# A change to a kernel

A Trainium2 kernel in raw Bass. Each change is traced through the code before it is run; then its result is given, and at the end why.

## The inputs

From the reference program:

~~~python
kernel_name = 'mk_gnn_preln_d1_gnn_r8_89997f'
_drawn_inputs = setup_inputs
def setup_inputs(seed: int=0):
    np.random.seed(seed)
    _w = jnp.asarray
    def _rec_inputs():
        import jax
        import jax.numpy as jnp
        _gk = jax.random.key(seed)
        x = -0.0009044 + 1 * jax.random.normal(jax.random.fold_in(_gk, 1), (12500, 32), jnp.float32)
        _s = jax.random.randint(jax.random.fold_in(_gk, 2), (200000,), 0, 12500, jnp.int32)
        _d = jax.random.randint(jax.random.fold_in(_gk, 3), (200000,), 0, 12500, jnp.int32)
        _loop = jnp.arange(12500, dtype=jnp.int32)
        src = jnp.concatenate([_s, _d, _loop])
        dst = jnp.concatenate([_d, _s, _loop])
        _o = jnp.argsort(dst, stable=True)
        src = src[_o]
        dst = dst[_o]
        edge_attr_32 = 0.000196303 + 1.00016 * jax.random.normal(jax.random.fold_in(_gk, 11), (412500, 32), jnp.float32)
        return (x, src, dst, edge_attr_32)
    x, src, dst, edge_attr_32 = _rec_inputs()
    def _L0_gnn_setup():
        import jax, jax.numpy as jnp
        import numpy as np
        N_NODES = 6250
        N_EDGES = 100000
        X_DIM = 32
        E_DIM = 32
        HID = 64
        OUT = 32
        key = jax.random.key(seed)
        ks = jax.random.split(key, 6)
        x = jax.random.normal(ks[0], (N_NODES, X_DIM), dtype=jnp.float32)
        edge_index = jax.random.randint(ks[1], (2, N_EDGES), 0, N_NODES, dtype=jnp.int64)
        edge_attr = jax.random.normal(ks[2], (N_EDGES, E_DIM), dtype=jnp.float32)
        in_dim = 2 * X_DIM + E_DIM
        W1 = jax.random.normal(ks[3], (in_dim, HID), dtype=jnp.float32) * (1.0 / np.sqrt(in_dim))
        b1 = jnp.zeros((HID,), dtype=jnp.float32)
        W2 = jax.random.normal(ks[4], (HID, OUT), dtype=jnp.float32) * (1.0 / np.sqrt(HID))
        b2 = jnp.zeros((OUT,), dtype=jnp.float32)
        return {'x': x, 'edge_index': edge_index, 'edge_attr': edge_attr, 'W1': W1, 'b1': b1, 'W2': W2, 'b2': b2}
    _L0_gnn_all = _L0_gnn_setup()
    _L0_gnn_in = {k: v for k, v in _L0_gnn_all.items() if k in ('W1', 'b1', 'W2', 'b2')}
    del _L0_gnn_all
    return {'x': x, 'src': src, 'dst': dst, 'edge_attr_32': edge_attr_32, 'L0_gnn_W1': _L0_gnn_in['W1'], 'L0_gnn_b1': _L0_gnn_in['b1'], 'L0_gnn_W2': _L0_gnn_in['W2'], 'L0_gnn_b2': _L0_gnn_in['b2']}
def setup_inputs(seed=0):
    import zlib
    import numpy as np
    out = dict(_drawn_inputs(seed))
    spreads = {'L0_gnn_b1': (0.0, 0.1), 'L0_gnn_b2': (0.0, 0.1)}
    factors = {}
    for name, (base, spread) in spreads.items():
        noise = np.random.default_rng([zlib.crc32(name.encode()), seed]).standard_normal(out[name].shape)
        drawn = base * np.exp(spread * noise) if base else spread * noise
        out[name] = jnp.asarray(drawn.astype(out[name].dtype))
    for name, factor in factors.items():
        out[name] = (out[name] * factor).astype(out[name].dtype)
    return out
~~~

## The kernel

This version passes the check below. Parts that the changes do not touch are left out, as marked.

~~~python
from contextlib import ExitStack
# ... lines 2 to 7 stand in the diff
ALU = mybir.AluOpType
ACT = mybir.ActivationFunctionType
AX = mybir.AxisListType
P = 128
Q = 4
COLS = 8
CE = P * COLS
RING = 8
# ... lines 16 to 21 stand in the diff
EPS = 1e-5
def gnn_layer(nc, x, src, dst, edge_attr, W1, b1, W2, b2, out):
    N, D = x.shape
    E = src.shape[0]
    HID = W1.shape[1]
    C = -(-E // CE)
    LAST = E - CE
    T = -(-N // P)
    TAIL = N - (T - 1) * P
# ... lines 31 to 36 stand in the diff
    assert FULLP < P
    h_dram = nc.dram_tensor("h_rows", (N, D), F32, kind="Internal").ap()
    term_dram = nc.dram_tensor("term_rows", (NP_ROWS, HID), F32, kind="Internal").ap()
# ... lines 40 to 45 stand in the diff
    with ctx:
        def sb(name, shape, dt=F32):
            return ctx.enter_context(nc.sbuf_tensor(name, shape, dt))
        def pb(name, shape=(P, 4 * P)):
            return ctx.enter_context(nc.psum_tensor(name, list(shape), F32))
        def sem(name):
# ... lines 52 to 59 stand in the diff
        idx_ring = sb("idx_ring", [P, RING, COLS], I32)
        loc_ring = sb("loc_ring", [P, RING, ANY], BF16)
        keep_ring = sb("keep_ring", [P, RING, 2 * P], BF16)
        end_ring = sb("end_ring", [P, RING, COLS], BF16)
        term_ring = sb("term_ring", [P, RING, P])
        edge_hot = sb("edge_hot", [P, 2, 2, 2 * P])
        end_hot = sb("end_hot", [P, 2, COLS, WIN])
        feat_t = sb("feat_t", [P, 2, 4 * P])
# ... lines 68 to 81 stand in the diff
        b1_col = sb("b1_col", [P, 1])
        b2_col = sb("b2_col", [P, 1])
        wrong = sb("wrong", [P, NB + 2])
        places = sb("places", [P, 2, NB])
        worst = sb("worst", [P, 1])
        flag_f = sb("flag_f", [1, 1])
        flag = sb("flag", [1, 1], I32)
        any_idx = sb("any_idx", [P, 2, Q], I32)
        mean = sb("mean", [P, T])
        var = sb("var", [P, T])
# ... lines 92 to 97 stand in the diff
        term_stage = best[:, 0:T * HID].rearrange("p (t k) -> p t k", k=HID)
# ... lines 99 to 105 stand in the diff
        ps_val = pb("ps_val")
        ps_biased = pb("ps_biased")
# ... lines 108 to 110 left out
        ps_spare = pb("ps_spare")
        val_sums = ps_val[:, 0:2 * P]
        biased = ps_biased[:, 0:2 * P]
# ... lines 114 to 119 stand in the diff
        PIECES = [(0, FULLP // 16 * 16), (FULLP // 16 * 16, FULLP)]
        s_names = """const_ready root_ready blocks_ready attr_set w_in row_pad pads dst_in firsts_in x_win_in
# ... lines 122 to 127 stand in the diff
            any_in any_gather_begun any_turned any_t_ready any_hid_sum any_hid_ready
            any_val_sum any_val_ready any_begun any_zero any_done any_all_done"""
        S = {n: sem(n) for n in s_names.split()}
        s_gather = [sem(f"gathered{r}") for r in range(RING)]
# ... lines 132 to 137 stand in the diff
        s_staged_out = [sem(f"stage_out{n}") for n in range(2)]
        s_ht_turned, s_ht_out, s_term_made, s_term_out = (
            [sem(f"{n}{par}") for par in range(2)]
# ... lines 141 to 143 left out
        part = Q * -(-TG // 4)
        h_parts = [(a, min(a + part, T)) for a in range(0, T, part)]
        out_parts = [(a, min(a + OUT_PART, T)) for a in range(0, T, OUT_PART)]
# ... lines 147 to 153 stand in the diff
        def later(i, n):
            return not known(i) or n > 0
        def steps(eng, step, after={}):
            for v in range(PRE):
                step(0, v)
                if v in after:
                    after[v]()
# ... lines 161 to 166 stand in the diff
            any_step(E // ANY, E - ANY)
        def even_dmas(dma, dram, tile, to_dram, t0, t1, done):
# ... lines 169 to 178 left out
        def win_dmas(dma, dram, tile, to_dram, t0, t1, done):
            full = min(t1, T - 1)
            d = dram[t0 * P:full * P, :].rearrange("(t p) d -> p t d", p=P)
            s_ = tile[:, t0:full, :]
            (dma(d, s_) if to_dram else dma(s_, d)).then_inc(done, 16)
            if t1 == T:
                d = dram[(T - 1) * P:N, :]
                s_ = tile[0:TAIL, T - 1, :]
                (dma(d, s_) if to_dram else dma(s_, d)).then_inc(done, 16)
# ... lines 188 to 205 left out
        def _(sp):
            for n, (a, z) in enumerate(halves):
                even_dmas(sp.dma_start, x, x_even, False, a, z, s_x[n])
            sp.dma_start(x_even[FULLP:FULLP + 1, REST:T, :],
                         x[0:T - REST, :].rearrange("(p t) d -> p t d", p=1)).then_inc(s_x[1], 16)
            def load_idx(at, slot):
                sp.dma_start(idx_ring[:, slot, :].rearrange("p (b q) -> p b q", b=2),
# ... lines 213 to 218 stand in the diff
                             loc_dram[bass.ds(s, 1), :].rearrange("a (r e) -> (a r) e", r=2).unsqueeze(1)
                             .broadcast_to([2, WIN, ANY])).then_inc(s_aux[slot], 16)
                for b in range(2):
                    sp.dma_start(term_ring[HID * b:HID * b + HID, slot, HID * b:HID * b + HID],
                                 term_dram[bass.ds(first, WIN), :]).then_inc(s_aux[slot], 16)
                sp.dma_start(keep_ring[:, slot, :],
                             keep_dram[bass.ds(s, 1), :].rearrange("a (q c) -> (a q) c", q=Q).unsqueeze(1)
                             .broadcast_to([Q, D, 2 * P])).then_inc(s_aux[slot], 16)
                sp.dma_start(end_ring[:, slot, :], end_dram[bass.ds(s, 1), :].rearrange("a (p k) -> (a p) k", p=P)
# ... lines 228 to 242 stand in the diff
            sp.dma_start(firsts[:, C - 1:C],
                         dst[LAST:LAST + 1].rearrange("(a c) -> a c", a=1)).then_inc(S["firsts_in"], 16)
            for n, (a, z) in enumerate(halves):
# ... lines 246 to 252 stand in the diff
                r = rows_of(b)
                sp.wait_ge(S["keep_staged"], b + 1)
                sp.dma_start(keep_dram[b * P:b * P + r, :],
                             keep_stage[0:r, b % 2, :, :].rearrange("p q c -> p (q c)")).then_inc(s_staged_out[b % 2], 16)
                sp.wait_ge(S["end_staged"], b + 1)
# ... lines 258 to 264 stand in the diff
                sp.wait_ge(s_term_out[0], (groups + 1) // 2)
# ... lines 266 to 273 stand in the diff
                sp.wait_ge(s_staged_out[n], 48 * ((NB + 1 - n) // 2))
            sp.wait_ge(S["term_stored"], 16 * (1 + len(h_parts)))
            for s in range(RING - LAG):
                load_aux(s, s)
            def step(s, slot, at):
                sp.wait_ge(S["feat_turned"], s - (RING - 1))
                load_idx(at, slot)
# ... lines 281 to 298 stand in the diff
                def any_step(c, at):
                    sp.wait_ge(S["any_done"], c + 1)
                    sp.dma_start(feat[:, 0, 0:Q, D:2 * D],
# ... lines 302 to 314 left out
        def _(pool):
            nc.gpsimd.memset(ident[:], 0.0).then_inc(S["const_ready"], 1)
            pool.wait_ge(S["const_ready"], 1)
            nc.gpsimd.affine_select(out=ident[:], in_=ident[:], compare_op=ALU.not_equal, fill=1.0, base=0,
# ... lines 319 to 324 stand in the diff
                    k = HID * a + D * z
                    pool.dma_start(w1_blk[k:k + D, HID * a:HID * a + HID], W1[row:row + D, :]).then_inc(S["w_in"], 16)
                pool.dma_start(w2_blk[HID * a:HID * a + HID, D * a:D * a + D], W2).then_inc(S["w_in"], 16)
# ... lines 328 to 333 stand in the diff
            def step(i, v):
                slot = v % RING
# ... lines 336 to 345 stand in the diff
                def any_step(c, at):
# ... lines 347 to 356 left out
        def _(pe):
            pe.wait_ge(S["const_ready"], 2)
            pe.wait_ge(S["w_in"], 16 * NBD)
            def turn_h(g):
                for n, (a, z) in enumerate(h_parts):
                    if a == Q * g:
                        pe.wait_ge(s_hwin[n], 32 if z == T else 16)
# ... lines 364 to 369 left out
            for g in range(TG):
# ... lines 371 to 373 left out
                pe.matmul(ps_made[g % 2][:, 2 * P:4 * P], turned_h[g % 2][:, g // 2 % 2, :],
                          w1_dst[:].rearrange("p t k -> p (t k)"), start=True, stop=True
                          ).then_inc(s_term_made[g % 2], 1)
                if g + 2 < TG:
# ... lines 378 to 384 stand in the diff
                for c in range(4):
                    to = 2 * P * (c % 2) + P * (c // 2)
                    mm = pe.transpose(ps_feat[:, to:to + P],
                                      feat[:, slot, 2 * c:2 * c + 2, :].rearrange("p a k -> p (a k)"), ident[:])
                mm.then_inc(S["feat_turned"], 1)
            def first_layer(i, v):
                slot, two = v % RING, v % 2
                pe.wait_ge(S["feat_t_ready"], i * RING + v + 1)
# ... lines 393 to 398 stand in the diff
                          start=False, stop=True, skip_group_check=True).then_inc(S["hid_sum"], 1)
            def second_layer(i, v):
# ... lines 401 to 404 left out
                for r in range(2):
                    mm = pe.matmul(val_sums[HID * r:HID * r + HID, :], w2_blk[:],
                                   hidden[:, two, r, :, :].rearrange("p b n -> p (b n)"), start=True, stop=True,
                                   skip_group_check=True)
                mm.then_inc(S["val_sum"], 1)
            def turn_ends(i, v):
# ... lines 411 to 414 left out
                for b in range(2):
                    mm = pe.transpose(ps_ends[:, P * b:P * b + P], running[:, two, b, :], ident[:])
                mm.then_inc(S["ends_turned"], 1)
            def pick_ends(i, v):
# ... lines 419 to 423 left out
                for b in range(2):
                    mm = pe.matmul(ps_pick, ends[:, two, b, :],
# ... lines 426 to 447 stand in the diff
            pick_ends(0, C - 2)
            turn_ends(0, C - 1)
            pick_ends(0, C - 1)
            pe.wait_ge(S["flag_ready"], 1)
            with pe.If(pe.value_load(flag[0:1, 0:1], min_val=0, max_val=1)):
                def any_step(c, at):
# ... lines 454 to 458 left out
                    pe.transpose(ps_ends[:, 0:P], ends[:, 0, 0, :], ident[:]).then_inc(S["any_turned"], 1)
                    pe.wait_ge(S["any_t_ready"], c * 2 + 2)
                    for k in range(2):
                        pe.matmul(ps_hid[:, P * k:P * k + P], w1_blk[:], feat_t[:, 0, P * k:P * k + P],
                                  start=True, stop=False, skip_group_check=True)
                        mm = pe.matmul(ps_hid[:, P * k:P * k + P],
# ... lines 465 to 468 left out
                    for k in range(2):
                        mm = pe.matmul(val_sums[HID * k:HID * k + HID, 0:P], w2_blk[:],
# ... lines 471 to 475 left out
            for g in range(TG):
# ... lines 477 to 479 left out
                for t in range(Q * g, min(Q * g + Q, T)):
                    mm = pe.transpose(bank[:, P * (t % Q):P * (t % Q) + P], best[:, P * t:P * t + P], ident[:])
                mm.then_inc(S["fin_turned"], 1)
        @block.scalar
        def _(act):
# ... lines 485 to 503 left out
            for b in range(NB):
# ... lines 505 to 507 left out
                for half in range(2):
                    mm = nc.scalar.activation(
                        loc_stage[0:r, b % 2, :].rearrange("r (a c b p) -> r b p c a", a=2, b=2, c=2)[:, half, :, :, :],
                        dst_rows[0:r, b, ANY * half:ANY * half + ANY].rearrange("r (p c a) -> r p c a", c=2, a=2),
# ... lines 512 to 517 stand in the diff
                load_attr((v + AHEAD) * CE, v % AHEAD)
            def rectify(i, v):
# ... lines 520 to 526 left out
            def take_features(i, v, at):
                act.wait_ge(S["feat_turned"], i * RING + v + 1)
                nc.scalar.copy(feat_t[:, v % 2, :], ps_feat[:]).then_inc(S["feat_t_ready"], 1)
# ... lines 530 to 539 left out
            def step(i, v, at):
# ... lines 541 to 552 left out
            turns = (C - lead) // RING - 2
# ... lines 554 to 566 left out
            with act.If(act.value_load(flag[0:1, 0:1], min_val=0, max_val=1)):
                def any_step(c, at):
                    act.wait_ge(S["any_turned"], c + 1)
                    nc.scalar.copy(feat_t[:, 0, 0:2 * P], ps_feat[:, 0:2 * P]).then_inc(S["any_t_ready"], 1)
                    nc.scalar.copy(running[:, 0, 0, :], ps_ends[:, 0:P]).then_inc(S["any_t_ready"], 1)
# ... lines 572 to 579 left out
        def _(dve):
            nc.vector.memset(root_first[:], 1.0).then_inc(S["root_ready"], 1)
            nc.vector.memset(w1_blk[:], 0.0).then_inc(S["blocks_ready"], 1)
# ... lines 583 to 591 stand in the diff
            n = 0
            for i, (a, z) in enumerate(halves):
                dve.wait_ge(s_x[i], PER_HALF[i] + 16 * i)
                nc.vector.reduce_sum(mean[0:NPART, a:z], x_even[0:NPART, a:z, :], AX.X).then_inc(S["norm_step"], 1)
                dve.wait_ge(S["norm_step"], n + 1)
                nc.vector.tensor_scalar(mean[0:NPART, a:z], mean[0:NPART, a:z], 1.0 / D, None,
                                        ALU.mult).then_inc(S["norm_step"], 1)
                dve.wait_ge(S["norm_step"], n + 2)
                nc.vector.tensor_tensor(cent[0:NPART, a:z, :], x_even[0:NPART, a:z, :],
                                        mean[0:NPART, a:z].unsqueeze(2).broadcast_to([NPART, z - a, D]),
                                        ALU.subtract).then_inc(S["cent_done"], 1)
# ... lines 603 to 608 left out
            nc.vector.tensor_scalar(var[0:NPART, :], var[0:NPART, :], 1.0 / D, EPS, ALU.mult,
                                    ALU.add).then_inc(S["var_ready"], 1)
# ... lines 611 to 613 left out
            for a, z in halves:
                nc.vector.scalar_tensor_tensor(out=h_even[0:NPART, a:z, :], in0=cent[0:NPART, a:z, :],
# ... lines 616 to 621 stand in the diff
            nc.vector.tensor_scalar(base[:, 1, :], base[:, 0, :], -1.0, None, ALU.mult).then_inc(S["base_step"], 1)
            nc.vector.tensor_scalar(base[:, 2, :], base[:, 0, :], 1.0, None, ALU.subtract).then_inc(S["base_step"], 1)
            for n in range(2):
                nc.vector.memset(is_end[n][:, CE - Q:CE], 1.0).then_inc(S["stage_pad"], 1)
            dve.wait_ge(S["base_step"], 3)
            dve.wait_ge(S["stage_pad"], 2)
            for b in range(NB):
# ... lines 629 to 645 left out
                for half in range(2):
                    lo = ANY * half
                    mm = nc.vector.scalar_tensor_tensor(
# ... lines 649 to 652 left out
                mm.then_inc(S["end_staged"], 1)
            nc.vector.tensor_reduce(places[:, 0, :], dst_rows[:, :, 0:Q], AX.X, ALU.min).then_inc(S["check_step"], 1)
# ... lines 655 to 657 left out
            nc.vector.tensor_tensor(places[:, 0, :], base[:, 0, :], places[:, 0, :],
                                    ALU.subtract).then_inc(S["check_step"], 1)
            nc.vector.tensor_tensor(places[:, 1, :], places[:, 1, :], base[:, 0, :],
                                    ALU.subtract).then_inc(S["check_step"], 1)
            dve.wait_ge(S["check_step"], 4)
            nc.vector.tensor_scalar(places[:, 1, :], places[:, 1, :], WIN - 1.0, None,
                                    ALU.subtract).then_inc(S["check_step"], 1)
            dve.wait_ge(S["check_step"], 5)
# ... lines 666 to 678 stand in the diff
                                             keep_ring[:, v % RING, :], biased, 0.0, ALU.mult,
                                             ALU.max).then_inc(S["run_ready"], 1)
            def place_edges(i, v):
# ... lines 682 to 684 left out
                nc.vector.tensor_scalar(edge_hot[:, v % 2, :, :].rearrange("p b c -> p (b c)"),
                                        loc_ring[:, v % RING, :], place[:, 0:1], None,
                                        ALU.is_equal).then_inc(S["edge_hot_ready"], 1)
            def place_ends(i, v):
                if later(i, v - 1):
                    dve.wait_ge(S["pick_ready"], i * RING + v - 1)
                nc.vector.tensor_tensor(end_hot[:, v % 2, :, :], iota_view,
                                        end_ring[:, v % RING, :].unsqueeze(2).broadcast_to([P, COLS, WIN]),
                                        ALU.is_equal).then_inc(S["end_hot_ready"], 1)
            def keep_best(i, v):
                at = dve.value_load(firsts[0:1, bass.ds(i * RING + v, 1)], min_val=0, max_val=N - 1)
# ... lines 696 to 699 left out
                    dve.wait_ge(S["best_zero"], 1)
                for q in range(Q):
# ... lines 702 to 715 stand in the diff
            def check():
                dve.wait_ge(S["flag_turned"], 1)
# ... lines 718 to 724 stand in the diff
            place_ends(0, C - 1)
            keep_best(0, C - 2)
            scan(0, C - 1)
            keep_best(0, C - 1)
            dve.wait_ge(S["best_done"], C)
            dve.wait_ge(S["flag_ready"], 1)
            with dve.If(dve.value_load(flag[0:1, 0:1], min_val=0, max_val=1)):
                nc.vector.memset(best[:], 0.0).then_inc(S["any_zero"], 1)
                dve.wait_ge(S["any_zero"], 1)
                dve.sem_inc(S["any_done"], 1)
                def any_step(c, at_):
# ... lines 736 to 738 left out
                    with dve.Fori(0, P) as p:
                        for q in range(Q):
                            at = dve.value_load(any_dst[0:1, bass.ds(p * Q + q, 1)], min_val=0, max_val=N - 1)
# ... lines 742 to 747 left out
            dve.wait_ge(S["x_win_in"], 32)
            n = 0
            for i, (a, z) in enumerate(out_parts):
# ... lines 751 to 758 left out
                nc.vector.tensor_tensor(result[:, a:z, :], result[:, a:z, :], h_win[:, a:z, :],
                                        ALU.max).then_inc(S["fin_step"], 1)
# ... lines 761 to 769 stand in the diff
    import numpy as np
# ... lines 771 to 784 left out
~~~

## The check

Each version is built for the chip and then run in the instruction-level simulator with its race detector on. The run must end, and the outputs must be finite and agree with the reference within bounds. A version can fail by a data race, a semaphore race, a deadlock, NaN or inf, wrong values, a read of memory that it has not written, or a refusal by the build. The simulator fills memory that was never written with NaN and refuses most reads of bytes that still belong to an earlier tile. The race detector takes semaphore waits and drains, with what follows from them, as order. Queue order serves between TensorE's matmuls and transposes, except in the row-tile case below; on another engine it does not order a compute instruction's write after an earlier compute instruction's read, whatever the distance. It also counts as data races, when nothing orders them, two engines on one PSUM bank and 32-partition quadrant, reads included; two matmuls from different row tiles of one tiling mode into one bank and quadrant; and two Pool instructions in which different Q7 cores both read or both write the same 16 partitions, the cores being counted from each operand's start partition. A wait on an engine's compute instruction covers its earlier compute instructions. Most reads of SBUF or PSUM bytes last written under another tensor's name are refused, padding included.

## Change 1, to the kernel above

~~~diff
--- before.py
+++ after.py
@@ -2,6 +2,8 @@
 import concourse.bass as bass
 from concourse import mybir
 F32 = mybir.dt.float32
+F32R = mybir.dt.float32r
+F16 = mybir.dt.float16
 BF16 = mybir.dt.bfloat16
 I32 = mybir.dt.int32
 U32 = mybir.dt.uint32
@@ -16,6 +18,9 @@
 PRE = 3
 LAG = 2
 AHEAD = 4
+MIX = P
+GROUP = 8
+KEYS = 4
 WIN = 64
 ANY = P * Q
 OUT_PART = 28
@@ -31,6 +36,10 @@
     TG = -(-T // Q)
     NB = -(-C // P)
     NP_ROWS = T * P + WIN
+    BATCHES = (C - PRE) // 2
+    CLASSES = -(-T // GROUP)
+    ONE_TILE = T - GROUP * (CLASSES - 1) <= Q
+    assert ONE_TILE
     assert D == 32 and HID == 64 and W2.shape[1] == D and (C - PRE) % RING == 0
     FULLP = N // T
     REST = N - FULLP * T
@@ -40,6 +49,7 @@
     loc_dram = nc.dram_tensor("loc_rows", (C, CE), BF16, kind="Internal").ap()
     keep_dram = nc.dram_tensor("keep_rows", (C, CE), BF16, kind="Internal").ap()
     end_dram = nc.dram_tensor("end_rows", (C, CE), BF16, kind="Internal").ap()
+    key_dram = nc.dram_tensor("key_rows", (PRE + 2 * BATCHES + 2, 2 * MIX), F16, kind="Internal").ap()
     def rows_of(b):
         return min(P, C - b * P)
     ctx = ExitStack()
@@ -52,8 +62,10 @@
             return ctx.enter_context(nc.semaphore(name))
         best = sb("best", [P, NP_ROWS])
         h_win = sb("h_win", [P, Q * TG, D])
-        x_even = sb("x_even", [P, T, D])
-        dst_rows = sb("dst_rows", [P, NB, CE], I32)
+        hot = sb("hot", [P, CLASSES, 2 * MIX], F32R)
+        table = [sb(f"table{n}", [P, Q * TG, D], F32R) for n in range(2)]
+        masked = sb("masked", [P, 2, 2 * MIX])
+        key_ring = sb("key_ring", [P, KEYS, 2, 2, MIX], F16)
         firsts = sb("firsts", [1, C], I32)
         feat = sb("feat", [P, RING, COLS, 2 * D])
         attr_ring = sb("attr_ring", [P, AHEAD, COLS * D])
@@ -68,14 +80,15 @@
         hidden = sb("hidden", [P, 2, 2, 2, P])
         running = sb("running", [P, 2, 2, P])
         ends = sb("ends", [P, 2, 2, P])
-        loc_stage = sb("loc_stage", [P, 2, CE], BF16)
-        keep_stage = sb("keep_stage", [P, 2, Q, 2 * P], BF16)
-        end_stage = sb("end_stage", [P, 2, CE], BF16)
         zeros = sb("zeros", [WIN, HID])
         ident = sb("ident", [P, P])
         iota_i = sb("iota_i", [P, WIN], I32)
         place_i = sb("place_i", [P, 1], I32)
         place = sb("place", [P, 1])
+        class_i = sb("class_i", [P, CLASSES], I32)
+        class_at = sb("class_at", [P, CLASSES])
+        group_at = sb("group_at", [P, 2])
+        w1_rep = sb("w1_rep", [P, HID])
         w1_blk = sb("w1_blk", [P, P])
         w1_dst = sb("w1_dst", [P, Q, HID])
         w2_blk = sb("w2_blk", [P, 2 * D])
@@ -92,6 +105,20 @@
         rstd = sb("rstd", [P, T])
         base = sb("base", [P, 3, NB])
         root_first = sb("root_first", [P, 1])
+        x_even = h_win[:, 0:T, :]
+        x_win = feat[:].rearrange("p r c k -> p (r c k)")[:, 0:T * D].rearrange("p (t d) -> p t d", d=D)
+        at = T * HID
+        dst_rows = best[:, at:at + NB * CE].bitcast(I32).rearrange("p (b e) -> p b e", b=NB)
+        at += NB * CE
+        src_half = best[:, at:at + NB * ANY].bitcast(I32).rearrange("p (b e) -> p b e", b=NB)
+        assert at + NB * ANY <= NP_ROWS
+        loc_stage, end_stage = (loc_ring[:].rearrange("p r e -> p (r e)")[:, n * 2 * CE:(n + 1) * 2 * CE].rearrange(
+            "p (a e) -> p a e", a=2) for n in range(2))
+        keep_stage = keep_ring[:].rearrange("p (a q) e -> p a q e", a=2)
+        key_part = [z.rearrange("p a b c -> p (a b c)").bitcast(I32).rearrange("p (b e) -> p b e", b=NB)
+                    for z in (ends[:], running[:])]
+        key_stage = key_ring[:].rearrange("p k c a e -> p (k c a e)")[:, 0:NB * 2 * MIX].rearrange(
+            "p (b a e) -> p b a e", b=NB, a=2)
         cent = best[:, 0:T * D].rearrange("p (t d) -> p t d", d=D)
         sq = best[:, T * D:2 * T * D].rearrange("p (t d) -> p t d", d=D)
         h_even = sq
@@ -99,7 +126,7 @@
         turned_h = [running[:, par, :, :] for par in range(2)]
         falls = [end_hot[:].rearrange("p a k n -> p (a k n)"), edge_hot[:].rearrange("p a b c -> p (a b c)")]
         is_end = [feat_t[:].rearrange("p a c -> p (a c)"), hidden[:].rearrange("p a r c n -> p (a r c n)")]
-        result = feat[:].rearrange("p r c k -> p (r c k)")[:, 0:Q * TG * D].rearrange("p (t d) -> p t d", d=D)
+        result = best[:, 0:Q * TG * D].rearrange("p (t d) -> p t d", d=D)
         any_dst = loc_ring[0:1, 0:2, :].rearrange("p r e -> p (r e)").bitcast(I32)
         ps_feat = pb("ps_feat")
         ps_hid = pb("ps_hid")
@@ -114,6 +141,7 @@
         ps_ends = ps_turned[:, 0:2 * P]
         ps_pick = ps_picked[:, 0:Q * WIN]
         ps_flag = ps_spare[:, 0:P]
+        row_sums = [ps_spare[:, 2 * MIX * t:2 * MIX * t + 2 * MIX] for t in range(2)]
         ps_made = [ps_biased, ps_spare]
         iota_view = ps_iota[:].rearrange("p (k n) -> p k n", n=WIN)
         fin_bank = [ps_feat[:], ps_hid[:], ps_val[:], ps_spare[:]]
@@ -122,6 +150,7 @@
             cent_done sq_done var_ready std_ready norm_step h_even_done h_stored
             base_step fall_done keep_staged end_staged loc_staged stage_pad zeros_ready term_stored
             chunk_begun feat_turned feat_t_ready edge_hot_ready end_hot_ready hid_sum hid_ready val_sum val_ready
+            src_in key_step key_staged key_stored high_ready low_ready cols_cleared hot_ready hot_used mask_done
             run_ready ends_turned ends_ready pick_ready best_done best_zero
             check_step worst_ready flag_turned flag_ready
             fin_turned fin_max fin_step out_ready out_done
@@ -132,6 +161,7 @@
         s_attr = [sem(f"attr_in{r}") for r in range(AHEAD)]
         s_idx = [sem(f"idx_in{r}") for r in range(RING)]
         s_aux = [sem(f"aux_in{r}") for r in range(RING)]
+        s_key = [sem(f"key_in{r}") for r in range(KEYS)]
         s_x = [sem(f"x_in{n}") for n in range(2)]
         s_hwin = [sem(f"h_win_in{n}") for n in range(4)]
         s_any_gather = [sem(f"any_gathered{q}") for q in range(Q)]
@@ -147,7 +177,7 @@
         PER_HALF = [16 * (sum(z > a for a, z in PIECES) + (REST > t0)) for t0, _ in halves]
         EVEN = sum(PER_HALF)
         attr = edge_attr.rearrange("e f -> (e f)")
-        NBD = 4 + 2 + 2 + 2 * Q
+        NBD = 4 + 2 + 2 + 3 * Q
         AUX = 16 * 5
         def known(s):
             return isinstance(s, int)
@@ -161,6 +191,9 @@
             with eng.Fori(0, (C - PRE) // RING) as i:
                 for u in range(RING):
                     step(i, PRE + u)
+        def got(slot, turn):
+            per = 16 * (COLS - 1)
+            return 16 * COLS + turn * per if slot < PRE else turn * per + per
         def any_steps(eng, any_step):
             with eng.Fori(0, E // ANY) as c:
                 any_step(c, c * ANY)
@@ -213,6 +246,10 @@
                              src[at:at + CE].rearrange("(b p q) -> p b q", b=2, q=Q)
                              if known(at) else src[bass.ds(at, CE)].rearrange("(b p q) -> p b q", b=2, q=Q)
                              ).then_inc(s_idx[slot], 16)
+            def load_key(row, slot):
+                sp.dma_start(key_ring[:, slot, :, :, :].rearrange("p c a e -> p (c a e)"),
+                             key_dram[bass.ds(row, 2), :].rearrange("(o c) e -> o (c e)", o=1)
+                             .broadcast_to([P, 4 * MIX])).then_inc(s_key[slot], 16)
             def load_aux(s, slot):
                 first = sp.value_load(firsts[0:1, bass.ds(s, 1)], min_val=0, max_val=N - 1)
                 sp.dma_start(loc_ring[:, slot, :],
@@ -228,15 +265,20 @@
                              ).then_inc(s_aux[slot], 16)
             for s in range(RING):
                 load_idx(s * CE, s)
-            sp.wait_ge(S["row_pad"], 1)
+            sp.wait_ge(S["row_pad"], 2)
             for b in range(NB):
                 whole = min(P, C - 1 - b * P)
                 sp.dma_start(dst_rows[0:whole, b, :],
                              dst[b * P * CE:(b * P + whole) * CE].rearrange("(r e) -> r e", e=CE)
                              ).then_inc(S["dst_in"], 16)
+                sp.dma_start(src_half[0:whole, b, :],
+                             src[b * P * CE:(b * P + whole) * CE].rearrange("(r e) -> r e", e=CE)[:, 0:ANY]
+                             ).then_inc(S["src_in"], 16)
                 if b == NB - 1:
                     sp.dma_start(dst_rows[whole:whole + 1, b, :],
                                  dst[LAST:E].rearrange("(r e) -> r e", r=1)).then_inc(S["dst_in"], 16)
+                    sp.dma_start(src_half[whole:whole + 1, b, :],
+                                 src[LAST:LAST + ANY].rearrange("(r e) -> r e", r=1)).then_inc(S["src_in"], 16)
             sp.dma_start(firsts[:, 0:C - 1],
                          dst[0:(C - 1) * CE].rearrange("(a c e) -> a c e", a=1, e=CE)[:, :, 0],
                          allow_slow_non_contiguous=True).then_inc(S["firsts_in"], 16)
@@ -246,7 +288,7 @@
                 sp.wait_ge(S["h_even_done"], n + 1)
                 even_dmas(sp.dma_start, h_dram, h_even, True, a, z, S["h_stored"])
             sp.wait_ge(S["h_stored"], EVEN)
-            sp.wait_ge(S["pads"], 1)
+            sp.wait_ge(S["pads"], 2)
             for n, (a, z) in enumerate(h_parts):
                 win_dmas(sp.dma_start, h_dram, h_win, False, a, z, s_hwin[n])
             for b in range(NB):
@@ -258,7 +300,14 @@
                 sp.dma_start(end_dram[b * P:b * P + r, :], end_stage[0:r, b % 2, :]).then_inc(s_staged_out[b % 2], 16)
                 sp.wait_ge(S["loc_staged"], b + 1)
                 sp.dma_start(loc_dram[b * P:b * P + r, :], loc_stage[0:r, b % 2, :]).then_inc(s_staged_out[b % 2], 16)
+            sp.wait_ge(S["key_staged"], 1)
+            for b in range(NB):
+                r = rows_of(b)
+                sp.dma_start(key_dram[b * P:b * P + r, :], key_stage[0:r, b, :, :].rearrange("r a e -> r (a e)")
+                             ).then_inc(S["key_stored"], 16)
             sp.wait_ge(S["zeros_ready"], 1)
+            sp.dma_start(key_dram[C:C + 2, :].rearrange("c (p k) -> (c p) k", k=32), zeros[0:16, 0:16].bitcast(F16)
+                         ).then_inc(S["key_stored"], 16)
             sp.dma_start(term_dram[T * P:NP_ROWS, :], zeros[:]).then_inc(S["term_stored"], 16)
             for a, z in h_parts:
                 groups = -(-z // Q)
@@ -266,8 +315,9 @@
                 sp.wait_ge(s_term_out[1], groups // 2)
                 sp.dma_start(term_dram[a * P:z * P, :].rearrange("(t p) k -> p t k", p=P),
                              term_stage[:, a:z, :]).then_inc(S["term_stored"], 16)
-            sp.wait_ge(S["h_stored"], EVEN)
-            win_dmas(sp.dma_start, x, x_even, False, 0, T, S["x_win_in"])
+            sp.wait_ge(S["key_stored"], 16 * (NB + 1))
+            for m in range(KEYS):
+                load_key(PRE + 2 * m, m)
             sp.wait_ge(S["firsts_in"], 32)
             sp.wait_ge(S["blocks_ready"], 3)
             for n in range(2):
@@ -281,18 +331,29 @@
                 if not known(s) or s - LAG >= RING:
                     sp.wait_ge(S["pick_ready"], s - (LAG + RING - 1))
                 load_aux(s - LAG, (slot - LAG) % RING)
-            turns = (C - LAG - 1 - RING) // RING
-            for s in range(RING, RING + LAG):
+            def next_key(i, n):
+                sp.wait_ge(S["mask_done"], i * 8 + 2 * (n - KEYS + 1))
+                load_key(i * 8 + (PRE + 2 * n), n % KEYS)
+            ahead = RING + 4
+            turns = (C - 1 - ahead) // RING
+            for s in range(RING, ahead):
                 step(s, s % RING, s * CE)
             with sp.Fori(0, turns) as i:
                 for u in range(RING):
-                    v = RING + LAG + u
+                    v = ahead + u
                     step(i * RING + v, v % RING, i * (RING * CE) + v * CE)
-            for s in range(RING + LAG + RING * turns, C):
+                    if u % 2 == 0:
+                        next_key(i, KEYS + u // 2)
+            for s in range(ahead + RING * turns, C):
                 step(s, s % RING, s * CE if s < C - 1 else LAST)
+                if s % 2 == 0:
+                    next_key(0, (s - 4) // 2)
             for s in range(C - LAG, C):
                 sp.wait_ge(S["pick_ready"], s - (RING - 1))
                 load_aux(s, s % RING)
+            next_key(0, BATCHES)
+            sp.wait_ge(S["feat_turned"], C)
+            win_dmas(sp.dma_start, x, x_win, False, 0, T, S["x_win_in"])
             sp.wait_ge(S["best_done"], C)
             sp.wait_ge(S["flag_ready"], 1)
             with sp.If(sp.value_load(flag[0:1, 0:1], min_val=0, max_val=1)):
@@ -319,6 +380,7 @@
                                     pattern=[[-1, P]], channel_multiplier=1).then_inc(S["const_ready"], 1)
             nc.gpsimd.iota(iota_i[:], pattern=[[1, WIN]], base=1, channel_multiplier=0).then_inc(S["const_ready"], 1)
             nc.gpsimd.iota(place_i[:], pattern=[[0, 1]], base=0, channel_multiplier=1).then_inc(S["const_ready"], 1)
+            nc.gpsimd.iota(class_i[:], pattern=[[P, CLASSES]], base=0, channel_multiplier=1).then_inc(S["const_ready"], 1)
             pool.wait_ge(S["blocks_ready"], 3)
             for a in range(2):
                 for z, row in enumerate((0, 2 * D)):
@@ -328,6 +390,7 @@
                 pool.dma_start(b1_col[HID * a:HID * a + HID, :], b1.rearrange("(p a) -> p a", a=1)).then_inc(S["w_in"], 16)
             pool.wait_ge(S["pads"], 1)
             for t in range(Q):
+                pool.dma_start(w1_rep[D * t:D * t + D, :], W1[0:D, :]).then_inc(S["w_in"], 16)
                 pool.dma_start(w1_dst[D * t:D * t + D, t, :], W1[D:2 * D, :]).then_inc(S["w_in"], 16)
                 pool.dma_start(b2_col[D * t:D * t + D, :], b2.rearrange("(p a) -> p a", a=1)).then_inc(S["w_in"], 16)
             pool.wait_ge(S["h_stored"], EVEN)
@@ -336,10 +399,11 @@
                 pool.wait_ge(s_idx[slot], (i + v // RING) * 16 + 16)
                 pool.sem_inc(S["chunk_begun"], 1)
                 for k in range(COLS):
-                    nc.gpsimd.indirect_dma_start(
-                        feat[:, slot, k, 0:D], None, h_dram,
-                        bass.IndirectOffsetOnAxis(ap=idx_ring[:, slot, k:k + 1].bitcast(U32), axis=0),
-                    ).then_inc(s_gather[slot], 16)
+                    if k != Q - 1 or (known(i) and v < PRE):
+                        nc.gpsimd.indirect_dma_start(
+                            feat[:, slot, k, 0:D], None, h_dram,
+                            bass.IndirectOffsetOnAxis(ap=idx_ring[:, slot, k:k + 1].bitcast(U32), axis=0),
+                        ).then_inc(s_gather[slot], 16)
             steps(pool, step)
             pool.wait_ge(S["flag_ready"], 1)
             with pool.If(pool.value_load(flag[0:1, 0:1], min_val=0, max_val=1)):
@@ -378,7 +442,7 @@
                     turn_h(g + 2)
             def turn_features(i, v):
                 slot, turn = v % RING, i + v // RING
-                pe.wait_ge(s_gather[slot], turn * (16 * COLS) + 16 * COLS)
+                pe.wait_ge(s_gather[slot], got(slot, turn))
                 pe.wait_ge(S["attr_set"], i * RING + v + 1)
                 if later(i, v):
                     pe.wait_ge(S["feat_t_ready"], i * RING + v)
@@ -393,6 +457,12 @@
                 if later(i, v):
                     pe.wait_ge(S["hid_ready"], i * RING + v)
                 pe.matmul(ps_hid[:], w1_blk[:], feat_t[:, two, :], start=True, stop=False, skip_group_check=True)
+                if not known(i) or v >= PRE:
+                    m, part = i * 4 + (v - PRE) // 2, (v - PRE) % 2
+                    pe.wait_ge(S["mask_done"], m * 2 + 2)
+                    for t in range(2):
+                        pe.matmul(ps_hid[HID:P, 2 * P:3 * P], w1_rep[:], masked[:, t, MIX * part:MIX * part + MIX],
+                                  start=False, stop=False, skip_group_check=True)
                 pe.wait_ge(S["edge_hot_ready"], i * RING + v + 1)
                 pe.wait_ge(s_aux[slot], (i + v // RING) * AUX + AUX)
                 pe.matmul(ps_hid[:], term_ring[:, slot, :], edge_hot[:, two, :, :].rearrange("p b c -> p (b c)"),
@@ -426,22 +496,52 @@
                                    end_hot[:, two, Q * b:Q * b + Q, :].rearrange("p q n -> p (q n)"),
                                    start=(b == 0), stop=(b == 1))
                 mm.then_inc(S["pick_ready"], 1)
+            def select(m, classes):
+                for c in classes:
+                    if c == 0 and not (known(m) and m == 0):
+                        pe.wait_ge(S["mask_done"], m * 2)
+                    pe.wait_ge(S["hot_ready"], m * CLASSES + (c + 1))
+                    for t in range(1 if c == CLASSES - 1 else 2):
+                        last = CLASSES - 1 if t == 0 else CLASSES - 2
+                        for half in range(2):
+                            at = GROUP * c + Q * t
+                            mm = pe.matmul(row_sums[t], table[half][:, at:at + Q, :].rearrange("p t d -> p (t d)"),
+                                           hot[:, c, :], start=(c == 0 and half == 0),
+                                           stop=(c == last and half == 1), skip_group_check=True)
+                    mm.then_inc(S["hot_used"], 1)
+            GAPS = (((0, 1), (2,), (3, 4), (5,), (6,)), ((7, 8), (9, 10), (11, 12), (), ()))
             def step(i, v):
+                if not known(i) or v == PRE - 1:
+                    gaps = GAPS[(v - PRE + 1) % 2]
+                    m = i * 4 + (v - PRE + 1) // 2
+                else:
+                    gaps = ((),) * 5
+                    m = 0
                 if later(i, v):
                     first_layer(i, v - 1)
+                select(m, gaps[0])
                 if later(i, v - 1):
                     turn_ends(i, v - 2)
+                select(m, gaps[1])
                 turn_features(i, v)
+                select(m, gaps[2])
                 if later(i, v):
                     second_layer(i, v - 1)
+                select(m, gaps[3])
                 if later(i, v - 1):
                     pick_ends(i, v - 2)
+                select(m, gaps[4])
             def turn_worst():
                 pe.wait_ge(S["worst_ready"], 1)
                 pe.transpose(ps_flag[0:1, :], worst[:], ident[:]).then_inc(S["flag_turned"], 1)
             for par in range(2):
                 pe.wait_ge(s_term_out[par], (TG + 1 - par) // 2)
-            steps(pe, step, {1: turn_worst})
+            def begin_mixed():
+                turn_worst()
+                pe.wait_ge(S["low_ready"], 1)
+                pe.wait_ge(S["flag_ready"], 1)
+                pe.wait_ge(S["cols_cleared"], RING)
+            steps(pe, step, {1: begin_mixed})
             first_layer(0, C - 1)
             turn_ends(0, C - 2)
             second_layer(0, C - 1)
@@ -512,6 +612,8 @@
                         ACT.Identity, bias=base[0:r, 1, b:b + 1])
                 mm.then_inc(S["loc_staged"], 1)
             node_terms(act, nc.scalar.copy, 0)
+            act.wait_ge(S["pads"], 2)
+            nc.scalar.copy(table[0][:], h_win[:]).then_inc(S["high_ready"], 1)
             for v in range(RING):
                 set_attr(0, v)
                 act.wait_ge(S["attr_set"], v + 1)
@@ -583,9 +685,9 @@
             nc.vector.memset(w2_blk[:], 0.0).then_inc(S["blocks_ready"], 1)
             nc.vector.memset(term_ring[:], 0.0).then_inc(S["blocks_ready"], 1)
             nc.vector.memset(dst_rows[:, NB - 1, :], 0).then_inc(S["row_pad"], 1)
+            nc.vector.memset(src_half[:, NB - 1, :], 0).then_inc(S["row_pad"], 1)
             nc.vector.memset(wrong[:], 0.0)
-            nc.vector.memset(w1_dst[:], 0.0)
-            nc.vector.memset(h_win[:, T - 1:Q * TG, :], 0.0).then_inc(S["pads"], 1)
+            nc.vector.memset(w1_dst[:], 0.0).then_inc(S["pads"], 1)
             nc.vector.memset(zeros[:], 0.0).then_inc(S["zeros_ready"], 1)
             for n in range(2):
                 nc.vector.memset(keep_stage[:, n, :, 0:1], 0.0)
@@ -616,6 +718,9 @@
                                                scalar=0.0,
                                                in1=rstd[0:NPART, a:z].unsqueeze(2).broadcast_to([NPART, z - a, D]),
                                                op0=ALU.max, op1=ALU.mult).then_inc(S["h_even_done"], 1)
+            nc.vector.memset(h_win[:, T - 1:Q * TG, :], 0.0).then_inc(S["pads"], 1)
+            for slot in range(PRE, RING):
+                nc.vector.memset(feat[:, slot, Q - 1, 0:D], 0.0).then_inc(S["cols_cleared"], 1)
             dve.wait_ge(S["dst_in"], 16 * (NB + 1))
             nc.vector.tensor_copy(base[:, 0, :], dst_rows[:, :, 0]).then_inc(S["base_step"], 1)
             dve.wait_ge(S["base_step"], 1)
@@ -666,13 +771,47 @@
             nc.vector.tensor_reduce(wrong[:, NB:NB + 2], places[:], AX.X, ALU.max).then_inc(S["check_step"], 1)
             dve.wait_ge(S["check_step"], 6)
             nc.vector.tensor_reduce(worst[:], wrong[:], AX.X, ALU.max).then_inc(S["worst_ready"], 1)
-            dve.wait_ge(S["const_ready"], 4)
+            dve.wait_ge(S["src_in"], 16 * (NB + 1))
+            mixed_src = src_half[:].rearrange("p b (e q) -> p b e q", q=Q)[:, :, :, Q - 1]
+            high, low = key_part
+            nc.vector.tensor_scalar(high, mixed_src, 10, 7, ALU.logical_shift_right,
+                                    ALU.logical_shift_left).then_inc(S["key_step"], 1)
+            nc.vector.tensor_scalar(low, mixed_src, P - 1, None, ALU.bitwise_and).then_inc(S["key_step"], 1)
+            dve.wait_ge(S["key_step"], 2)
+            nc.vector.tensor_tensor(key_stage[:, :, 0, :], high, low, ALU.add).then_inc(S["key_step"], 1)
+            dve.wait_ge(S["key_step"], 3)
+            nc.vector.tensor_scalar(high, mixed_src, 7, GROUP - 1, ALU.logical_shift_right,
+                                    ALU.bitwise_and).then_inc(S["key_step"], 1)
+            dve.wait_ge(S["key_step"], 4)
+            nc.vector.tensor_copy(key_stage[:, :, 1, :], high).then_inc(S["key_staged"], 1)
+            dve.wait_ge(S["const_ready"], 5)
+            nc.vector.tensor_copy(class_at[:], class_i[:])
+            for k in range(Q):
+                for t in range(2):
+                    nc.vector.memset(group_at[D * k:D * k + D, t:t + 1], float(Q * t + k))
             nc.vector.tensor_copy(place[0:WIN, :], place_i[0:WIN, :])
             nc.vector.tensor_scalar(place[WIN:P, :], place_i[WIN:P, :], float(WIN), None, ALU.subtract)
             for k in range(COLS):
                 nc.vector.tensor_copy(iota_view[:, k, :], iota_i[:])
             nc.vector.engine_nop().then_inc(S["const_ready"], 1)
             node_terms(dve, nc.vector.tensor_copy, 1)
+            dve.wait_ge(S["high_ready"], 1)
+            nc.vector.tensor_tensor(table[1][:], h_win[:], table[0][:].bitcast(F32), ALU.subtract).then_inc(S["low_ready"], 1)
+            def build_hot(i, n, classes):
+                dve.wait_ge(s_key[n % KEYS], i * 16 + (n // KEYS * 16 + 16))
+                for c in classes:
+                    if later(i, n):
+                        dve.wait_ge(S["hot_used"], i * (4 * CLASSES) + ((n - 1) * CLASSES + c + 1))
+                    nc.vector.tensor_scalar(hot[:, c, :].rearrange("p (c e) -> p c e", c=2),
+                                            key_ring[:, n % KEYS, :, 0, :], class_at[:, c:c + 1], None,
+                                            ALU.is_equal).then_inc(S["hot_ready"], 1)
+            def mask_rows(i, n):
+                dve.wait_ge(S["hot_used"], i * (4 * CLASSES) + (n * CLASSES + CLASSES))
+                for t in range(2):
+                    nc.vector.scalar_tensor_tensor(
+                        out=masked[:, t, :].rearrange("p (c e) -> p c e", c=2), in0=key_ring[:, n % KEYS, :, 1, :],
+                        scalar=group_at[:, t:t + 1], in1=row_sums[t].rearrange("p (c e) -> p c e", c=2),
+                        op0=ALU.is_equal, op1=ALU.mult).then_inc(S["mask_done"], 1)
             def scan(i, v):
                 dve.wait_ge(S["val_ready"], i * RING + v + 1)
                 nc.vector.tensor_tensor_scan(running[:, v % 2, :, :].rearrange("p b c -> p (b c)"),
@@ -702,14 +841,26 @@
                     col = best[D * q:D * q + D, bass.ds(at, WIN)]
                     mm = nc.vector.tensor_tensor(col, ps_pick[D * q:D * q + D, WIN * q:WIN * q + WIN], col, ALU.max)
                 mm.then_inc(S["best_done"], 1)
+            EARLY, LATE = range(0, 7), range(7, CLASSES)
             def step(i, v):
                 if later(i, v - 1):
                     scan(i, v - 2)
                 place_edges(i, v)
+                if not known(i):
+                    if (v - PRE) % 2 == 0:
+                        build_hot(i, (v - PRE) // 2 + 1, EARLY)
+                        mask_rows(i, (v - PRE) // 2)
+                    else:
+                        build_hot(i, (v - PRE) // 2 + 1, LATE)
+                elif v:
+                    build_hot(i, 0, (EARLY, LATE)[v - 1])
                 if later(i, v):
                     place_ends(i, v - 1)
                 if later(i, v - 1):
                     keep_best(i, v - 2)
+                if known(i):
+                    dve.wait_ge(S["feat_turned"], v + 1)
+                    nc.vector.memset(feat[:, v, Q - 1, 0:D], 0.0).then_inc(S["cols_cleared"], 1)
                 if known(i) and v == 1:
                     dve.wait_ge(S["term_stored"], 16 * (1 + len(h_parts)))
                     nc.vector.memset(best[:], 0.0).then_inc(S["best_zero"], 1)
@@ -718,7 +869,7 @@
                 nc.vector.tensor_reduce(flag_f[:], ps_flag[0:1, :], AX.X, ALU.max).then_inc(S["check_step"], 1)
                 dve.wait_ge(S["check_step"], 7)
                 nc.vector.tensor_scalar(flag[:], flag_f[:], 0.0, None, ALU.is_gt).then_inc(S["flag_ready"], 1)
-            dve.wait_ge(S["const_ready"], 5)
+            dve.wait_ge(S["const_ready"], 6)
             dve.wait_ge(S["firsts_in"], 32)
             steps(dve, step, {1: check})
             scan(0, C - 2)
@@ -761,9 +912,9 @@
                 dve.wait_ge(S["fin_step"], i + 1)
                 if z == T:
                     nc.vector.tensor_tensor(result[0:TAIL, T - 1, :], result[0:TAIL, T - 1, :],
-                                            x_even[0:TAIL, T - 1, :], ALU.add)
+                                            x_win[0:TAIL, T - 1, :], ALU.add)
                     z = T - 1
-                nc.vector.tensor_tensor(result[:, a:z, :], result[:, a:z, :], x_even[:, a:z, :],
+                nc.vector.tensor_tensor(result[:, a:z, :], result[:, a:z, :], x_win[:, a:z, :],
                                         ALU.add).then_inc(S["out_ready"], 1)
 _OUT = "out_dram"
 def kernel(x, src, dst, edge_attr_32, L0_gnn_W1, L0_gnn_b1, L0_gnn_W2, L0_gnn_b2):
~~~

### Trace

1. The hunks, in order.
- Constants: F32R, F16, MIX=128, GROUP=8, KEYS=4, BATCHES, CLASSES; `key_dram`.
- Buffers: `x_even`, `dst_rows` and the three stages lose their own memory; `hot`, `table`, `masked`, `key_ring`, `class_*`, `group_at`, `w1_rep` are added.
- Aliases: `x_even` on `h_win`, `x_win` on `feat`, `dst_rows` and `src_half` on `best`, stages on `loc_ring` and `keep_ring`, `key_part` on `ends` and `running`, `key_stage` on `key_ring`, `result` on `best`.
- PSUM: `row_sums` in `ps_spare`. Semaphores: the key, hot, mask and `cols_cleared` set, and `s_key`.
- SP: src loads, key store and load, `next_key`, `ahead`, `x_win` load. Pool: class iota, `w1_rep`, 7 gathers after the first three chunks.
- PE: `got`, masked matmuls, `select`, `begin_mixed`. ACT: `table[0]`. DVE: memsets, keys, `build_hot`, `mask_rows`, column clears.

2. Constants. N=12500 and E=412500 give C=403, T=98, TG=25, NB=4, NP_ROWS=12608, BATCHES=200 and CLASSES=13. The last class holds 98-96=2 tiles, so `assert ONE_TILE` holds, and 400 % 8 = 0. In `best`, `dst_rows` takes 6272..10368 and `src_half` 10368..12416, which is under 12608. `key_dram` has 405 rows; the stores write 0..402 and then 403..404. SBUF grows by about 4 KiB per partition, with the named buffers far under the limit.

3. `h_win` now holds x first. Can the pad memset or the reload hit x while it is being read? SP waits `pads` at 2, which the DVE reaches only at `nc.vector.memset(h_win[:, T - 1:Q * TG, :], 0.0)`, after the `h_even` instructions. Whether the DVE has waited for its last read of `x_even` lies in left-out lines around `sq_done`; the printed chain through `var` makes it plausible. The pool's `wait_ge(S["pads"], 1)` still covers the `w1_dst` memset. The tail of tile 97, partitions 84..127, keeps its zeros, since the reload comes after `pads` 2.

4. `x_win` over `feat`: SP waits `feat_turned` at C. Every transpose of `feat` is then complete, and PE itself waited for gathers, attributes and clears. `result` over `best`: tile group g writes columns 128g..128g+127, while later transposes read from 512(g+1) up. These do not meet.

5. Gather counts. Slots 0 to 2 get 8 gathers in turn 0 (128) and 7 later (112 each): `16 * COLS + turn * per`. Slots 3 to 7 get 112 per turn. `got` agrees with the pool's condition.

6. Key ring. Four loads come first, rows 3, 5, 7 and 9. `turns` = (402-12)//8 = 48, so the SP loop covers s=12..395 and loads keys n=4..195. The unrolled tail at s=396, 398, 400 and 402 loads 196..199, then `next_key(0, BATCHES)` loads n=200 from rows 403..404, the zero rows. Each load waits `mask_done` for batch n-4, so slot n%4 is no longer read. `build_hot` waits 16 per four batches per slot, which matches.

7. `key_part` over `running`. The DVE writes `low` across all of `running` after its check steps, while `turned_h = [running[:, par, :, :] ...]` is staging for the node terms. Does anything order ACT's half against `low`? No printed line does: ACT's printed waits give no such order. The body of `node_terms` is left out, so a race is a real suspicion but is not settled here.

8. PE start flags in `select`. At c=0 the order is t=0 half 0 (start), t=0 half 1, then t=1 half 0 (start). Both `row_sums` lie in the single 2 KiB bank `ps_spare`, at columns 0..255 and 256..511. The Trainium skill's PSUM page says that a start clears the written-bits of the whole bank in the quadrants written, so t=1's start clears those of t=0. At c=1 the t=0 matmul has start False and meets clear bits, so it overwrites. Class 0's tiles 0..3 are lost for the mixed edges. This gives wrong values, if the run reaches an output.

9. Early steps and `cols_cleared`. The increments are `for slot in range(PRE, RING)`, five of them, and one in each of the DVE's known steps v=0, 1, 2, each after `dve.wait_ge(S["feat_turned"], v + 1)`. The Fori steps add none, because `i` is not known there. So the value 8 is reached only after the DVE's v=2 clear, which needs `feat_turned` at 3.
PE runs `steps(pe, step, {1: begin_mixed})`. In `steps`, `step(0, v)` is followed by `if v in after: after[v]()`. `begin_mixed` therefore runs after PE's step 1 and before its step 2.

10. By hand on PE. Step 0 does `turn_features(0, 0)`, so `feat_turned`=1. Step 1 does `first_layer(0, 0)`, then `turn_features(0, 1)`, so `feat_turned`=2, then `second_layer(0, 0)`. `begin_mixed` follows: `turn_worst`, `low_ready` 1, `flag_ready` 1, then `pe.wait_ge(S["cols_cleared"], RING)` with RING=8.
On the DVE, step 0 clears slot 0 (value 6). Step 1 clears slot 1 after `feat_turned` 2 (value 7), and `check` then sets `flag_ready` after PE's `flag_turned`. Step 2 runs `scan(0, 0)`, `place_edges`, `build_hot(0, 0, LATE)`, `place_ends` and `keep_best(0, 0)`, and its clear waits `feat_turned` 3. The third `feat_turned` comes from `turn_features(0, 2)` in PE's step 2, behind the wait for 8.

11. Could another source break the cycle? The printed increments of `feat_turned` are those of `turn_features` alone; the any path uses `any_turned`. Could the DVE stop even earlier, in `keep_best(0, 0)`? That needs `pick_ready`, which PE first produces in step 2 too, so the DVE may stop there first; either way PE's step 2 is needed. PE cannot pass at 7, and the DVE cannot add the eighth. The cycle is closed: PE waits on the DVE's third clear, and that clear waits on PE's third turn. It depends on no timing and no data.

12. Remaining places. At v=3, `mask_rows(0)` needs 13 `hot_used`, which PE's steps 2 and 3 would give; `masked` for batch 1 would be written after `hot_used` 26, later than PE's reads of batch 0 at steps 4 and 5. The slice `ps_hid[HID:P, 2 * P:3 * P]` matches column k=3: c=1 lands at 256 and the second half on partitions 64..127. These orders are sound, but are never reached.

13. Weighing. The wait for 8 in `begin_mixed` stops the run on every schedule, in the third chunk. The start flags of step 8 would spoil values only in a run that finishes. The race of step 7 would come earlier in the run, but rests on left-out lines. The forecast is a deadlock between PE and the DVE over `cols_cleared` and `feat_turned`.

Verdict before the run: it deadlocks (chance of passing: 2 in 100).

### Result

The version failed with a data race.

~~~text
RaceCondition: Single-core race (core 0)
WRITE(running) without proper synchronization with prior op READ(running) which is PE instruction #3, but this WRITE is only synchronized with PE instructions through #0.
Prior Instruction I-1316 :  PE Matmult wait:S[ht_out0]>=1 out=[dt.float32@ps_biased_set+256:[[512, 128], [1, 256]]] in=[dt.float32@w1_dst_set:[[256, 128], [1, 256]], dt.float32@running_set:[[512, 128], [1, 128]]] start_tensor_calc=True stop_tensor_calc=True tile_size=(128, 128) tile_position=(0, 0)  update:S[term_made0]++1
Current Instruction I-3104 : DVE TensorScalarPtr out=[dt.int32@running_set:[[512, 128], [1, 512]]] in=[dt.int32@best_set+10371:[[12608, 128], [4, 512]], 127] op0=AluOpType.bitwise_and reverse0=False op1=AluOpType.bypass reverse1=False apply_transpose=False is_tensor_scalar_addr=False is_scalar_tensor_tensor=False is_tensor_tensor_scan=False negate_second_output=False  update:S[key_step]++1
~~~

## Trying a fix

Step 7's suspicion is confirmed: I-3104 writes `low` over `running`, which PE's I-1316 (wait `ht_out0`, update `term_made0`) still reads as `turned_h`. Spare `masked` supplies 512 words without a new wait. The faults of steps 8 and 9 to 11 need curing too.

~~~diff
--- before.py
+++ after.py
@@ -116,6 +116,6 @@
             "p (a e) -> p a e", a=2) for n in range(2))
         keep_stage = keep_ring[:].rearrange("p (a q) e -> p a q e", a=2)
-        key_part = [z.rearrange("p a b c -> p (a b c)").bitcast(I32).rearrange("p (b e) -> p b e", b=NB)
-                    for z in (ends[:], running[:])]
+        key_part = [z.bitcast(I32).rearrange("p (b e) -> p b e", b=NB)
+                    for z in (ends[:].rearrange("p a b c -> p (a b c)"), masked[:].rearrange("p a e -> p (a e)"))]
         key_stage = key_ring[:].rearrange("p k c a e -> p (k c a e)")[:, 0:NB * 2 * MIX].rearrange(
             "p (b a e) -> p b a e", b=NB, a=2)
@@ -507,5 +507,5 @@
                             at = GROUP * c + Q * t
                             mm = pe.matmul(row_sums[t], table[half][:, at:at + Q, :].rearrange("p t d -> p (t d)"),
-                                           hot[:, c, :], start=(c == 0 and half == 0),
+                                           hot[:, c, :], start=(c == 0 and t == 0 and half == 0),
                                            stop=(c == last and half == 1), skip_group_check=True)
                     mm.then_inc(S["hot_used"], 1)
@@ -541,6 +541,7 @@
                 pe.wait_ge(S["low_ready"], 1)
                 pe.wait_ge(S["flag_ready"], 1)
+            def end_clears():
                 pe.wait_ge(S["cols_cleared"], RING)
-            steps(pe, step, {1: begin_mixed})
+            steps(pe, step, {1: begin_mixed, 2: end_clears})
             first_layer(0, C - 1)
             turn_ends(0, C - 2)
~~~

`masked` is next written by `mask_rows`, after the DVE's `key_step` waits, so `low` meets no other engine. The wait for 8 now follows PE's third turn and first pick, which the DVE's third clear needs. One start per batch keeps both halves of `row_sums`, since t=1 finds clear bits. No space is added. Remaining risks are left-out bodies, other aliases and float32r accuracy; a pass is likelier than not. Chance of passing: 66 in 100.

The patched version passed the check.

The run confirms the overlap is gone and that the run ends; it was not on a chip. Moving `low` cures the fault without a wait. The start flag and the later wait for `RING` were not tested alone; the latter holds PE's step 3 behind the DVE's third clear, though slot 0 returns only at chunk 8. Left to mend: `any_step` overwrites part of `x_win` in `feat` if the flag is set.

## Why change 1 failed

The checker decides it: a write must be ordered, by waits or drains and what follows from them, after another engine's earlier read of the same bytes. The Trainium skill's architecture page likewise calls unsynchronised access between engines a real hazard. Before the change, the printed DVE write to that buffer was `scan`, after `val_ready`, which comes after PE's node terms if ACT, whose lines there are left out, raises it after `val_sum`. On a chip the keys could replace turned features before PE projects them, or the features the keys, depending on timing.

The trace in hindsight. Step 7 found the right buffer and write, then set them aside because the body of `node_terms` is left out. The half it named is the one that I-1316 reads, since that waits for `ht_out0`, but it sought the order in ACT's waits alone; the reader is PE, and its `turned_h` operand is printed, as are the DVE's `src_in` wait and the place of `node_terms(dve, ...)` after the key work. Step 13 then ranked the deadlock first, though it granted that the race comes earlier.

The deadlock of steps 9 to 11 stands by the printed code, but the run stopped before it could show. The patched version has the wait for `RING` behind PE's step 2, which opens the cycle.

Step 8 stands by the skill's PSUM page if `start` sets `first_mm`, though no run shows wrong values from its start flags. Step 4 passed `x_win` without looking at the flagged path, where `any_step` writes `feat` after the load.

To carry over. When a change lends an existing buffer to new setup data, list every alias of it and every engine that reads or writes through one, and find what orders the new accesses against those; a race met in setup ranks before a deadlock in the later loop.
